# A change to a kernel

A Trainium2 kernel in raw Bass. Each change is traced through the code before it is run; then its result is given, and at the end why.

## The inputs

From the reference program:

~~~python
kernel_name = 'mk_adj_resnorm_d1_adj_r2_537992'
_drawn_inputs = setup_inputs
def setup_inputs(seed: int=0):
    np.random.seed(seed)
    _w = jnp.asarray
    def _rec_inputs():
        import jax
        import jax.numpy as jnp
        _gk = jax.random.key(seed)
        x = -0.0002422 + 1 * jax.random.normal(jax.random.fold_in(_gk, 1), (128, 128, 512), jnp.float32)
        _a = jax.random.bernoulli(jax.random.fold_in(_gk, 2), 0.125, (128, 128, 128))
        adj = _a.astype(jnp.int32)
        return (x, adj)
    x, adj = _rec_inputs()
    def _L0_gnn_setup():
        import jax, jax.numpy as jnp
        import numpy as np
        IN_DIM = 512
        OUT_DIM = 512
        BATCH = 128
        NUM_OBJS = 100
        key = jax.random.key(seed)
        k1, k2, k3, k4, k5 = jax.random.split(key, 5)
        stdv = 1.0 / np.sqrt(OUT_DIM)
        feature = jax.random.normal(k1, (BATCH, NUM_OBJS, IN_DIM), dtype=jnp.float32)
        graph = jax.random.randint(k2, (BATCH, NUM_OBJS, NUM_OBJS), 0, 2, dtype=jnp.int32)
        weight = jax.random.uniform(k3, (IN_DIM, OUT_DIM), dtype=jnp.float32, minval=-stdv, maxval=stdv)
        wq = jax.random.uniform(k4, (IN_DIM, OUT_DIM), dtype=jnp.float32, minval=-stdv, maxval=stdv)
        wk = jax.random.uniform(k5, (IN_DIM, OUT_DIM), dtype=jnp.float32, minval=-stdv, maxval=stdv)
        return {'feature': feature, 'graph': graph, 'weight': weight, 'wq': wq, 'wk': wk}
    _L0_gnn_all = _L0_gnn_setup()
    _L0_gnn_in = {k: v for k, v in _L0_gnn_all.items() if k in ('weight', 'wq', 'wk')}
    del _L0_gnn_all
    return {'x': x, 'adj': adj, 'L0_gnn_weight': _L0_gnn_in['weight'], 'L0_gnn_wq': _L0_gnn_in['wq'], 'L0_gnn_wk': _L0_gnn_in['wk']}
def setup_inputs(seed=0):
    import zlib
    import numpy as np
    out = dict(_drawn_inputs(seed))
    spreads = {}
    factors = {}
    for name, (base, spread) in spreads.items():
        noise = np.random.default_rng([zlib.crc32(name.encode()), seed]).standard_normal(out[name].shape)
        drawn = base * np.exp(spread * noise) if base else spread * noise
        out[name] = jnp.asarray(drawn.astype(out[name].dtype))
    for name, factor in factors.items():
        out[name] = (out[name] * factor).astype(out[name].dtype)
    return out
~~~

## The kernel

This version passes the check below.

~~~python
from contextlib import ExitStack
import concourse.bass as bass
from concourse import mybir
F32 = mybir.dt.float32
F32R = mybir.dt.float32r
I32 = mybir.dt.int32
ALU = mybir.AluOpType
ACT = mybir.ActivationFunctionType
AX_X = mybir.AxisListType.X
P = 128
G = 4
BANK = 512
EPS = 1e-5
def graph_attention_layernorm(nc, xt, x, adjt, w, wqt, wkt, out):
    groups, _, chunks, cols = xt.shape
    nodes = x.shape[1]
    d = x.shape[2]
    assert nodes == P and chunks * P == d == BANK and cols == G * nodes and G == chunks == 4
    assert groups % 2 == 0 and groups >= 6
    last_group = groups - 1
    half = (d + nodes) // 2
    w_tail = half - nodes
    v_from = BANK - half
    alpha_from = v_from + d
    x_g = x.rearrange("(g b) n d -> g n b d", b=G)
    out_g = out.rearrange("(g b) n d -> g n b d", b=G)
    ctx = ExitStack()
    with ctx:
        def sb(name, shape, dt=F32):
            return ctx.enter_context(nc.sbuf_tensor(name, shape, dt))
        def sem(name):
            return ctx.enter_context(nc.semaphore(name))
        w_raw = sb("w_raw", [P, chunks, d])
        wqt_raw = sb("wqt_raw", [P, chunks, d])
        wkt_raw = sb("wkt_raw", [P, chunks, d])
        m_hi = sb("m_hi", [P, chunks, d], F32R)
        m_lo = sb("m_lo", [P, chunks, d], F32R)
        w_hi = sb("w_hi", [P, chunks, half], F32R)
        w_lo = sb("w_lo", [P, chunks, half], F32R)
        wy_hi = sb("wy_hi", [P, chunks, G, half], F32R)
        wy_lo = sb("wy_lo", [P, chunks, G, half], F32R)
        xt_in = [sb(f"xt_in{s}", [P, chunks, cols]) for s in range(2)]
        xt_hi = [sb(f"xt_hi{s}", [P, chunks, cols], F32R) for s in range(2)]
        xt_lo = [sb(f"xt_lo{s}", [P, chunks, cols], F32R) for s in range(2)]
        x_in = [sb(f"x_in{s}", [P, G, d]) for s in range(2)]
        adj_in = [sb(f"adj_in{s}", [P, cols], I32) for s in range(2)]
        result = x_in
        v_hi = sb("v_hi", [P, G, d], F32R)
        v_lo = sb("v_lo", [P, G, d], F32R)
        masked = sb("masked", [P, cols])
        shifted = sb("shifted", [P, cols])
        expd = sb("expd", [P, cols])
        prob = sb("prob", [P, cols])
        p_hi = sb("p_hi", [P, cols], F32R)
        p_lo = sb("p_lo", [P, cols], F32R)
        row_max = sb("row_max", [P, G])
        row_sum = sb("row_sum", [P, G])
        row_inv = sb("row_inv", [P, G])
        stats = sb("stats", [P, G, 6])
        mean_gap, mean_sum, square_sum = sb("mean_gap", [P, G]), sb("mean_sum", [P, G]), sb("square_sum", [P, G])
        gap_term, square_term = sb("gap_term", [P, G]), sb("square_term", [P, G])
        mean = sb("mean", [P, G])
        var_eps = sb("var_eps", [P, G])
        minus_half = sb("minus_half", [P, G])
        rstd = sb("rstd", [P, G])
        wq_hi, wq_lo, wk_hi, wk_lo = v_hi, v_lo, xt_hi[1], xt_lo[1]
        pair = [ctx.enter_context(nc.psum_tensor(f"pair{i}", [P, 2 * BANK], F32)) for i in range(4)]
        bank = [pair[i // 2][:, (i % 2) * BANK:(i % 2 + 1) * BANK] for i in range(8)]
        v_of = [pair[b][:, v_from:alpha_from] for b in range(G)]
        alpha_of = [pair[b][:, alpha_from:alpha_from + nodes] for b in range(G)]
        def attended(g_is_last, b):
            return bank[b if g_is_last else 4 + b]
        wqk_loaded = [sem(f"wqk_loaded{o}") for o in range(chunks)]
        w_loaded = sem("w_loaded")
        xt_loaded = [sem(f"xt_loaded{s}") for s in range(2)]
        x_loaded = [sem(f"x_loaded{s}") for s in range(2)]
        adj_loaded = [sem(f"adj_loaded{s}") for s in range(2)]
        stored = [sem(f"stored{s}") for s in range(2)]
        m_done = sem("m_done")
        yt_done = sem("yt_done")
        v_done = sem("v_done")
        attn_done = sem("attn_done")
        wqk_hi_done = sem("wqk_hi_done")
        m_hi_done, w_hi_done = sem("m_hi_done"), sem("w_hi_done")
        xt_hi_done = sem("xt_hi_done")
        y_hi_done = sem("y_hi_done")
        v_hi_done = sem("v_hi_done")
        exp_done = sem("exp_done")
        p_hi_done = sem("p_hi_done")
        wqk_split, m_split, w_split = sem("wqk_split"), sem("m_split"), sem("w_split")
        xt_split = sem("xt_split")
        y_split = sem("y_split")
        v_split = sem("v_split")
        masked_done = sem("masked_done")
        max_done, clamp_done, shift_done = sem("max_done"), sem("clamp_done"), sem("shift_done")
        sum_done, inv_done, prob_done, p_split = (
            sem("sum_done"), sem("inv_done"), sem("prob_done"), sem("p_split"))
        residual_done = sem("residual_done")
        stats_done = sem("stats_done")
        halves_added, terms_done, var_done, normalised = (
            sem("halves_added"), sem("terms_done"), sem("var_done"), sem("normalised"))
        half_set, rstd_done = sem("half_set"), sem("rstd_done")
        softmax_parts = [(0, 3), (3, 4)]
        norm_parts = [(0, 2), (2, 3), (3, 4)]
        block = ctx.enter_context(nc.Block())
        def load_qk_weights(queue, o):
            queue.dma_start(wqt_raw[:, o, :], wqt[:, o, :]).then_inc(wqk_loaded[o], 16)
            queue.dma_start(wkt_raw[:, o, :], wkt[:, o, :]).then_inc(wqk_loaded[o], 16)
        @block.sync
        def _(sp):
            def load_xt(g, s):
                sp.dma_start(xt_in[s][:, :, :], xt[g, :, :, :]).then_inc(xt_loaded[s], 16)
            def load_adj(g, s):
                sp.dma_start(adj_in[s][:, :], adjt[g, :, :]).then_inc(adj_loaded[s], 16)
            def load_x(g, s):
                sp.dma_start(x_in[s][:, :, :], x_g[g, :, :, :]).then_inc(x_loaded[s], 16)
            def group(g, s, use, next_xt=True):
                sp.wait_ge(masked_done, (g + 1) * G)
                load_adj(g + 2, s)
                if next_xt:
                    sp.wait_ge(xt_split, (g + 2) * chunks)
                    load_xt(g + 3, 1 - s)
                sp.wait_ge(normalised, g + 1)
                sp.dma_start(out_g[g, :, :, :], result[s][:, :, :]).then_inc(stored[s], 16)
                sp.wait_ge(stored[s], use * 16)
                load_x(g + 2, s)
            for o in range(0, chunks, 2):
                load_qk_weights(sp, o)
            sp.dma_start(w_raw[:, :, :], w).then_inc(w_loaded, 16)
            load_xt(1, 1)
            load_adj(0, 0)
            load_x(0, 0)
            load_adj(1, 1)
            load_x(1, 1)
            sp.wait_ge(xt_split, chunks)
            load_xt(2, 0)
            with sp.Fori(0, groups // 2 - 2) as r:
                group(r * 2, 0, r + 1)
                group(r * 2 + 1, 1, r + 1)
            group(last_group - 3, 0, groups // 2 - 1)
            group(last_group - 2, 1, groups // 2 - 1, next_xt=False)
            sp.wait_ge(normalised, last_group)
            sp.dma_start(out_g[last_group - 1, :, :, :], result[0][:, :, :]).then_inc(stored[0], 16)
            for n, (b0, b1) in enumerate(norm_parts):
                sp.wait_ge(normalised, last_group + n + 1)
                sp.dma_start(out_g[last_group, :, b0:b1, :], result[1][:, b0:b1, :]).then_inc(stored[1], 16)
            sp.wait_ge(stored[0], groups // 2 * 16)
            sp.wait_ge(stored[1], (groups // 2 - 1 + len(norm_parts)) * 16)
        @block.tensor
        def _(pe):
            for o in range(chunks):
                pe.wait_ge(wqk_split, 2 * (o + 1))
                for i in range(chunks):
                    c = slice(i * P, (i + 1) * P)
                    terms = [(wq_hi, wk_hi), (wq_hi, wk_lo), (wq_lo, wk_hi)]
                    for n, (q, k) in enumerate(terms):
                        last = nc.tensor.matmul(bank[4 + i], q[:, o, c], k[:, o, :], start=o == n == 0,
                                                stop=o == chunks - 1 and n == len(terms) - 1)
                    if o == chunks - 1:
                        last.then_inc(m_done, 1)
            pe.wait_ge(m_split, chunks)
            def attend(b, last_one=False):
                c = slice(b * P, (b + 1) * P)
                terms = [(p_hi, v_hi), (p_hi, v_lo), (p_lo, v_hi)]
                for n, (p, v) in enumerate(terms):
                    last = nc.tensor.matmul(attended(last_one, b), p[:, c], v[:, b, :],
                                            start=n == 0, stop=n == len(terms) - 1)
                last.then_inc(attn_done, 1)
            def group(g, s, first=False):
                hi, lo = xt_hi[s], xt_lo[s]
                pe.wait_ge(xt_split, (g + 1) * chunks)
                for j in range(chunks):
                    if not first and j in (0, 2):
                        pe.wait_ge(masked_done, (g - 1) * G + j // 2 + 1)
                    c = slice(j * P, (j + 1) * P)
                    for i in range(chunks):
                        terms = [(m_hi, hi), (m_hi, lo), (m_lo, hi)]
                        for n, (m, t) in enumerate(terms):
                            last = nc.tensor.matmul(bank[j], m[:, i, c], t[:, i, :], start=i == n == 0,
                                                    stop=i == chunks - 1 and n == len(terms) - 1)
                    last.then_inc(yt_done, 1)
                if not first:
                    pe.wait_ge(p_split, g)
                    for b in range(G):
                        attend(b)
                pe.wait_ge(y_split, (g + 1) * chunks)
                if first:
                    pe.wait_ge(w_split, 2)
                for b in range(G):
                    if not first and b >= 2:
                        pe.wait_ge(residual_done, (g - 1) * G + (b - 1) * 2)
                    c = slice(b * P, (b + 1) * P)
                    for i in range(chunks):
                        terms = [(hi, w_hi, wy_hi), (hi, w_lo, wy_lo), (lo, w_hi, wy_hi)]
                        for n, (t, wn, wyn) in enumerate(terms):
                            first_term, last_term = i == n == 0, i == chunks - 1 and n == len(terms) - 1
                            nc.tensor.matmul(pair[b][:, v_from:BANK], t[:, i, c], wn[:, i, :],
                                             start=first_term, stop=last_term)
                            last = nc.tensor.matmul(pair[b][:, BANK:BANK + half], t[:, i, c], wyn[:, i, b, :],
                                                    start=first_term, stop=last_term)
                    last.then_inc(v_done, 1)
            group(0, 0, first=True)
            with pe.Fori(0, groups // 2 - 1) as r:
                group(r * 2 + 1, 1)
                group(r * 2 + 2, 0)
            group(last_group, 1)
            for n, (b0, b1) in enumerate(softmax_parts):
                pe.wait_ge(p_split, last_group + n + 1)
                for b in range(b0, b1):
                    attend(b, last_one=True)
        @block.scalar
        def _(act):
            for o in range(1, chunks, 2):
                load_qk_weights(act, o)
            act.dma_start(xt_in[0][:, :, :], xt[0, :, :, :]).then_inc(xt_loaded[0], 16)
            for o in range(chunks):
                act.wait_ge(wqk_loaded[o], 32)
                nc.scalar.copy(wq_hi[:, o, :], wqt_raw[:, o, :]).then_inc(wqk_hi_done, 1)
                nc.scalar.copy(wk_hi[:, o, :], wkt_raw[:, o, :]).then_inc(wqk_hi_done, 1)
            def split_xt(s, i):
                nc.scalar.copy(xt_hi[s][:, i, :], xt_in[s][:, i, :]).then_inc(xt_hi_done, 1)
            act.wait_ge(xt_loaded[0], 16)
            for i in range(chunks):
                split_xt(0, i)
            for i in range(chunks):
                act.wait_ge(m_done, i + 1)
                nc.scalar.copy(m_hi[:, i, :], bank[4 + i]).then_inc(m_hi_done, 1)
            act.wait_ge(w_loaded, 16)
            nc.scalar.copy(w_hi[:, :, :], w_raw[:, :, 0:half]).then_inc(w_hi_done, 1)
            for b in range(G):
                nc.scalar.copy(wy_hi[:, :, b, 0:w_tail], w_raw[:, :, half:d]).then_inc(w_hi_done, 1)
            def exponent(n, b0, b1):
                c = slice(b0 * P, b1 * P)
                act.wait_ge(shift_done, n)
                nc.scalar.activation(expd[:, c], shifted[:, c], ACT.Exp).then_inc(exp_done, 1)
            def split_p(n, b0, b1):
                c = slice(b0 * P, b1 * P)
                act.wait_ge(prob_done, n)
                nc.scalar.copy(p_hi[:, c], prob[:, c]).then_inc(p_hi_done, 1)
            def split_y(g, j):
                act.wait_ge(yt_done, g * chunks + j + 1)
                nc.scalar.copy(wy_hi[:, j, :, w_tail:half],
                               bank[j].rearrange("p (b n) -> p b n", b=G)).then_inc(y_hi_done, 1)
            def split_v(g, b):
                act.wait_ge(v_done, g * G + b + 1)
                nc.scalar.copy(v_hi[:, b, :], v_of[b]).then_inc(v_hi_done, 1)
            def group(g, s, use_next, first=False, last=False):
                if not last:
                    act.wait_ge(xt_loaded[1 - s], use_next * 16)
                    split_xt(1 - s, 0)
                    split_xt(1 - s, 1)
                split_y(g, 0)
                if not first:
                    exponent(g, 0, G)
                if not last:
                    split_xt(1 - s, 2)
                split_y(g, 1)
                if not first:
                    split_p(g, 0, G)
                if not last:
                    split_xt(1 - s, 3)
                split_y(g, 2)
                split_y(g, 3)
                for b in range(G):
                    if last and b == G - 1:
                        exponent(groups, *softmax_parts[0])
                        split_p(groups, *softmax_parts[0])
                    split_v(g, b)
            group(0, 0, 1, first=True)
            with act.Fori(0, groups // 2 - 1) as r:
                group(r * 2 + 1, 1, r + 2)
                group(r * 2 + 2, 0, r + 2)
            group(last_group, 1, 0, last=True)
            exponent(groups + 1, *softmax_parts[1])
            split_p(groups + 1, *softmax_parts[1])
        @block.vector
        def _(dve):
            def split(lo, whole, hi):
                return nc.vector.tensor_tensor(lo, whole, hi.bitcast(F32), ALU.subtract)
            def split_xt(g, s, i):
                dve.wait_ge(xt_hi_done, g * chunks + i + 1)
                split(xt_lo[s][:, i, :], xt_in[s][:, i, :], xt_hi[s][:, i, :]).then_inc(xt_split, 1)
            for o in range(chunks):
                for n, (lo, whole, hi) in enumerate([(wq_lo, wqt_raw, wq_hi), (wk_lo, wkt_raw, wk_hi)]):
                    dve.wait_ge(wqk_hi_done, 2 * o + n + 1)
                    split(lo[:, o, :], whole[:, o, :], hi[:, o, :]).then_inc(wqk_split, 1)
            for i in range(chunks):
                split_xt(0, 0, i)
            for i in range(chunks):
                dve.wait_ge(m_hi_done, i + 1)
                split(m_lo[:, i, :], bank[4 + i], m_hi[:, i, :]).then_inc(m_split, 1)
            dve.wait_ge(w_hi_done, 1)
            split(w_lo[:, :, :], w_raw[:, :, 0:half], w_hi[:, :, :]).then_inc(w_split, 1)
            for b in range(G):
                dve.wait_ge(w_hi_done, b + 2)
                last_split = split(wy_lo[:, :, b, 0:w_tail], w_raw[:, :, half:d], wy_hi[:, :, b, 0:w_tail])
            last_split.then_inc(w_split, 1)
            def split_y(g, j):
                dve.wait_ge(y_hi_done, g * chunks + j + 1)
                split(wy_lo[:, j, :, w_tail:half], bank[j].rearrange("p (b n) -> p b n", b=G),
                      wy_hi[:, j, :, w_tail:half]).then_inc(y_split, 1)
            def split_v_and_mask(g, s, b):
                dve.wait_ge(v_hi_done, g * G + b + 1)
                split(v_lo[:, b, :], v_of[b], v_hi[:, b, :]).then_inc(v_split, 1)
                c = slice(b * P, (b + 1) * P)
                nc.vector.scalar_tensor_tensor(out=masked[:, c], in0=adj_in[s][:, c], scalar=0.0,
                                               in1=alpha_of[b], op0=ALU.not_equal,
                                               op1=ALU.mult).then_inc(masked_done, 1)
            def by_batch(t, b0, b1):
                return t[:, b0 * P:b1 * P].rearrange("p (b n) -> p b n", b=b1 - b0)
            def over_n(t, b0, b1):
                return t[:, b0:b1].unsqueeze(2).to_broadcast([P, b1 - b0, nodes])
            def shift(n, masked_by, b0, b1):
                dve.wait_ge(masked_done, masked_by)
                nc.vector.reduce_max(row_max[:, b0:b1], by_batch(masked, b0, b1), AX_X).then_inc(max_done, 1)
                dve.wait_ge(max_done, n)
                nc.vector.tensor_scalar(row_max[:, b0:b1], row_max[:, b0:b1], 0.0, None,
                                        ALU.max).then_inc(clamp_done, 1)
                dve.wait_ge(clamp_done, n)
                nc.vector.scalar_tensor_tensor(out=by_batch(shifted, b0, b1), in0=by_batch(masked, b0, b1),
                                               scalar=0.0, in1=over_n(row_max, b0, b1), op0=ALU.max,
                                               op1=ALU.subtract).then_inc(shift_done, 1)
            def divide(n, b0, b1):
                dve.wait_ge(exp_done, n)
                nc.vector.reduce_sum(row_sum[:, b0:b1], by_batch(expd, b0, b1), AX_X).then_inc(sum_done, 1)
                dve.wait_ge(sum_done, n)
                nc.vector.reciprocal(row_inv[:, b0:b1], row_sum[:, b0:b1]).then_inc(inv_done, 1)
                dve.wait_ge(inv_done, n)
                nc.vector.tensor_tensor(by_batch(prob, b0, b1), by_batch(expd, b0, b1),
                                        over_n(row_inv, b0, b1), ALU.mult).then_inc(prob_done, 1)
            def split_p(n, b0, b1):
                c = slice(b0 * P, b1 * P)
                dve.wait_ge(p_hi_done, n)
                split(p_lo[:, c], prob[:, c], p_hi[:, c]).then_inc(p_split, 1)
            def residual(g, s, b, last_one):
                dve.wait_ge(attn_done, g * G + b + 1)
                nc.vector.tensor_tensor(x_in[s][:, b, :], attended(last_one, b), x_in[s][:, b, :],
                                        ALU.add).then_inc(residual_done, 1)
            def statistics(g, s, b):
                dve.wait_ge(residual_done, g * G + b + 1)
                nc.vector.bn_stats(stats[:, b, :], x_in[s][:, b, :]).then_inc(stats_done, 1)
            def moments(g, n, s, b0, b1, last_one=False):
                residual(g, s, b0, last_one)
                for b in range(b0 + 1, b1):
                    residual(g, s, b, last_one)
                    statistics(g, s, b - 1)
                statistics(g, s, b1 - 1)
                c = slice(b0, b1)
                mean_even, mean_odd = stats[:, c, 1], stats[:, c, 4]
                dve.wait_ge(stats_done, g * G + b1)
                nc.vector.tensor_tensor(mean_gap[:, c], mean_even, mean_odd, ALU.subtract)
                nc.vector.tensor_tensor(mean_sum[:, c], mean_even, mean_odd, ALU.add)
                nc.vector.tensor_tensor(square_sum[:, c], stats[:, c, 2], stats[:, c, 5],
                                        ALU.add).then_inc(halves_added, 1)
                dve.wait_ge(halves_added, n)
                nc.vector.scalar_tensor_tensor(out=gap_term[:, c], in0=mean_gap[:, c], scalar=0.25,
                                               in1=mean_gap[:, c], op0=ALU.mult, op1=ALU.mult)
                nc.vector.tensor_scalar(mean[:, c], mean_sum[:, c], 0.5, None, ALU.mult)
                nc.vector.tensor_scalar(square_term[:, c], square_sum[:, c], 1.0 / d, EPS, ALU.mult,
                                        ALU.add).then_inc(terms_done, 1)
                dve.wait_ge(terms_done, n)
                nc.vector.tensor_tensor(var_eps[:, c], square_term[:, c], gap_term[:, c],
                                        ALU.add).then_inc(var_done, 1)
            def normalise(n, s, b0, b1):
                dve.wait_ge(rstd_done, n)
                for b in range(b0, b1):
                    last = nc.vector.tensor_scalar(result[s][:, b, :], x_in[s][:, b, :],
                                                   mean[:, b:b + 1], rstd[:, b:b + 1],
                                                   ALU.subtract, ALU.mult)
                last.then_inc(normalised, 1)
            def group(g, s, use, first=False, last=False):
                use_before = use if s == 1 else use - 1
                if not first:
                    split_v_and_mask(g - 1, 1 - s, G - 1)
                    shift(g, g * G, 0, G)
                split_y(g, 0)
                if not first:
                    divide(g, 0, G)
                split_y(g, 1)
                if not first:
                    split_p(g, 0, G)
                split_y(g, 2)
                if not last:
                    split_xt(g + 1, 1 - s, 0)
                    split_xt(g + 1, 1 - s, 1)
                split_y(g, 3)
                if not first:
                    dve.wait_ge(x_loaded[1 - s], use_before * 16)
                    moments(g - 1, g, 1 - s, 0, G)
                dve.wait_ge(adj_loaded[s], use * 16)
                split_v_and_mask(g, s, 0)
                if not last:
                    split_xt(g + 1, 1 - s, 2)
                    split_xt(g + 1, 1 - s, 3)
                if not first:
                    normalise(g, 1 - s, 0, G)
                split_v_and_mask(g, s, 1)
                split_v_and_mask(g, s, 2)
            group(0, 0, 1, first=True)
            with dve.Fori(0, groups // 2 - 1) as r:
                group(r * 2 + 1, 1, r + 1)
                group(r * 2 + 2, 0, r + 2)
            group(last_group, 1, groups // 2, last=True)
            for n, part in enumerate(softmax_parts):
                if n == 1:
                    split_v_and_mask(last_group, 1, G - 1)
                shift(groups + n, last_group * G + part[1], *part)
                divide(groups + n, *part)
                split_p(groups + n, *part)
            dve.wait_ge(x_loaded[1], groups // 2 * 16)
            for n, part in enumerate(norm_parts):
                moments(last_group, groups + n, 1, *part, last_one=True)
                normalise(groups + n, 1, *part)
        @block.gpsimd
        def _(pool):
            nc.gpsimd.memset(minus_half[:, :], -0.5).then_inc(half_set, 1)
            pool.wait_ge(half_set, 1)
            def root(n, b0, b1):
                c = slice(b0, b1)
                pool.wait_ge(var_done, n)
                nc.gpsimd.tensor_tensor(rstd[:, c], var_eps[:, c], minus_half[:, c], ALU.pow).then_inc(rstd_done, 1)
            with pool.Fori(0, groups - 1) as g:
                root(g + 1, 0, G)
            for n, part in enumerate(norm_parts):
                root(groups + n, *part)
def kernel(x, adj, L0_gnn_weight, L0_gnn_wq, L0_gnn_wk):
    import numpy as np
    import concourse.bacc as bacc
    from concourse.bass_utils import run_bass_kernel_spmd
    x, adj = np.asarray(x), np.asarray(adj)
    batch, nodes, d = x.shape
    groups, chunks = batch // G, d // P
    def rows_in_chunks(m):
        m = np.asarray(m)
        return np.ascontiguousarray(m.reshape(chunks, P, m.shape[1]).transpose(1, 0, 2))
    arrays = {
        "xt": np.ascontiguousarray(x.reshape(groups, G, nodes, chunks, P).transpose(0, 4, 3, 1, 2)
                                   ).reshape(groups, P, chunks, G * nodes),
        "x": np.ascontiguousarray(x),
        "adjt": np.ascontiguousarray(adj.reshape(groups, G, nodes, nodes).transpose(0, 3, 1, 2)
                                     ).reshape(groups, nodes, G * nodes),
        "w": rows_in_chunks(L0_gnn_weight),
        "wqt": rows_in_chunks(np.asarray(L0_gnn_wq).T),
        "wkt": rows_in_chunks(np.asarray(L0_gnn_wk).T),
    }
    nc = bacc.Bacc("TRN2", target_bir_lowering=False, num_devices=1)
    args = {k: nc.dram_tensor(f"in_{k}", a.shape, mybir.dt.from_np(a.dtype), kind="ExternalInput").ap()
            for k, a in arrays.items()}
    out = nc.dram_tensor("out_y", x.shape, F32, kind="ExternalOutput").ap()
    graph_attention_layernorm(nc, **args, out=out)
    r = run_bass_kernel_spmd(nc, [{f"in_{k}": a for k, a in arrays.items()}], core_ids=[0])
    return r.results[0]["out_y"]
~~~

## The check

Each version is built for the chip and then run in the instruction-level simulator with its race detector on. The run must end, and the outputs must be finite and agree with the reference within bounds. A version can fail by a data race, a semaphore race, a deadlock, NaN or inf, wrong values, a read of memory that it has not written, or a refusal by the build. The simulator fills memory that was never written with NaN and refuses most reads of bytes that still belong to an earlier tile.

## Change 1, to the kernel above

~~~diff
--- before.py
+++ after.py
@@ -59,10 +59,12 @@
         stats = sb("stats", [P, G, 6])
         mean_gap, mean_sum, square_sum = sb("mean_gap", [P, G]), sb("mean_sum", [P, G]), sb("square_sum", [P, G])
         gap_term, square_term = sb("gap_term", [P, G]), sb("square_term", [P, G])
-        mean = sb("mean", [P, G])
+        minus_mean = sb("minus_mean", [P, G])
         var_eps = sb("var_eps", [P, G])
         minus_half = sb("minus_half", [P, G])
         rstd = sb("rstd", [P, G])
+        offset = sb("offset", [P, G])
+        ignored = sb("ignored", [P, G])
         wq_hi, wq_lo, wk_hi, wk_lo = v_hi, v_lo, xt_hi[1], xt_lo[1]
         pair = [ctx.enter_context(nc.psum_tensor(f"pair{i}", [P, 2 * BANK], F32)) for i in range(4)]
         bank = [pair[i // 2][:, (i % 2) * BANK:(i % 2 + 1) * BANK] for i in range(8)]
@@ -79,33 +81,33 @@
         m_done = sem("m_done")
         yt_done = sem("yt_done")
         v_done = sem("v_done")
+        v_head_done = sem("v_head_done")
         attn_done = sem("attn_done")
         wqk_hi_done = sem("wqk_hi_done")
         m_hi_done, w_hi_done = sem("m_hi_done"), sem("w_hi_done")
         xt_hi_done = sem("xt_hi_done")
         y_hi_done = sem("y_hi_done")
         v_hi_done = sem("v_hi_done")
+        v_head_hi_done = sem("v_head_hi_done")
         exp_done = sem("exp_done")
         p_hi_done = sem("p_hi_done")
+        normalised = sem("normalised")
         wqk_split, m_split, w_split = sem("wqk_split"), sem("m_split"), sem("w_split")
         xt_split = sem("xt_split")
         y_split = sem("y_split")
         v_split = sem("v_split")
+        v_head_split = sem("v_head_split")
         masked_done = sem("masked_done")
         max_done, clamp_done, shift_done = sem("max_done"), sem("clamp_done"), sem("shift_done")
         sum_done, inv_done, prob_done, p_split = (
             sem("sum_done"), sem("inv_done"), sem("prob_done"), sem("p_split"))
         residual_done = sem("residual_done")
         stats_done = sem("stats_done")
-        halves_added, terms_done, var_done, normalised = (
-            sem("halves_added"), sem("terms_done"), sem("var_done"), sem("normalised"))
-        half_set, rstd_done = sem("half_set"), sem("rstd_done")
-        softmax_parts = [(0, 3), (3, 4)]
+        halves_added, terms_done, var_done = sem("halves_added"), sem("terms_done"), sem("var_done")
+        half_set, rstd_done, offset_done = sem("half_set"), sem("rstd_done"), sem("offset_done")
+        softmax_parts = [(0, 2), (2, 4)]
         norm_parts = [(0, 2), (2, 3), (3, 4)]
         block = ctx.enter_context(nc.Block())
-        def load_qk_weights(queue, o):
-            queue.dma_start(wqt_raw[:, o, :], wqt[:, o, :]).then_inc(wqk_loaded[o], 16)
-            queue.dma_start(wkt_raw[:, o, :], wkt[:, o, :]).then_inc(wqk_loaded[o], 16)
         @block.sync
         def _(sp):
             def load_xt(g, s):
@@ -124,8 +126,8 @@
                 sp.dma_start(out_g[g, :, :, :], result[s][:, :, :]).then_inc(stored[s], 16)
                 sp.wait_ge(stored[s], use * 16)
                 load_x(g + 2, s)
-            for o in range(0, chunks, 2):
-                load_qk_weights(sp, o)
+            for o in range(chunks):
+                sp.dma_start(wqt_raw[:, o, :], wqt[:, o, :]).then_inc(wqk_loaded[o], 16)
             sp.dma_start(w_raw[:, :, :], w).then_inc(w_loaded, 16)
             load_xt(1, 1)
             load_adj(0, 0)
@@ -158,7 +160,6 @@
                                                 stop=o == chunks - 1 and n == len(terms) - 1)
                     if o == chunks - 1:
                         last.then_inc(m_done, 1)
-            pe.wait_ge(m_split, chunks)
             def attend(b, last_one=False):
                 c = slice(b * P, (b + 1) * P)
                 terms = [(p_hi, v_hi), (p_hi, v_lo), (p_lo, v_hi)]
@@ -166,7 +167,7 @@
                     last = nc.tensor.matmul(attended(last_one, b), p[:, c], v[:, b, :],
                                             start=n == 0, stop=n == len(terms) - 1)
                 last.then_inc(attn_done, 1)
-            def group(g, s, first=False):
+            def group(g, s, first=False, last_one=False):
                 hi, lo = xt_hi[s], xt_lo[s]
                 pe.wait_ge(xt_split, (g + 1) * chunks)
                 for j in range(chunks):
@@ -174,6 +175,8 @@
                         pe.wait_ge(masked_done, (g - 1) * G + j // 2 + 1)
                     c = slice(j * P, (j + 1) * P)
                     for i in range(chunks):
+                        if first and j == 0:
+                            pe.wait_ge(m_split, i + 1)
                         terms = [(m_hi, hi), (m_hi, lo), (m_lo, hi)]
                         for n, (m, t) in enumerate(terms):
                             last = nc.tensor.matmul(bank[j], m[:, i, c], t[:, i, :], start=i == n == 0,
@@ -183,36 +186,57 @@
                     pe.wait_ge(p_split, g)
                     for b in range(G):
                         attend(b)
-                pe.wait_ge(y_split, (g + 1) * chunks)
+                def head(b, i):
+                    return (pair[b][:, v_from:BANK],
+                            [(hi, w_hi[:, i, :]), (hi, w_lo[:, i, :]), (lo, w_hi[:, i, :])])
+                def tail(b, i):
+                    return (pair[b][:, BANK:BANK + half],
+                            [(hi, wy_hi[:, i, b, :]), (hi, wy_lo[:, i, b, :]), (lo, wy_hi[:, i, b, :])])
+                def multiply(b, halves):
+                    for i in range(chunks):
+                        if first and b == 0:
+                            pe.wait_ge(y_split, max(i + 1, 2))
+                        for n in range(3):
+                            for columns in halves:
+                                to, terms = columns(b, i)
+                                t, wy = terms[n]
+                                last = nc.tensor.matmul(to, t[:, i, b * P:(b + 1) * P], wy, start=i == n == 0,
+                                                        stop=i == chunks - 1 and n == 2)
+                    return last
                 if first:
                     pe.wait_ge(w_split, 2)
+                else:
+                    pe.wait_ge(y_split, (g + 1) * chunks)
                 for b in range(G):
                     if not first and b >= 2:
                         pe.wait_ge(residual_done, (g - 1) * G + (b - 1) * 2)
-                    c = slice(b * P, (b + 1) * P)
-                    for i in range(chunks):
-                        terms = [(hi, w_hi, wy_hi), (hi, w_lo, wy_lo), (lo, w_hi, wy_hi)]
-                        for n, (t, wn, wyn) in enumerate(terms):
-                            first_term, last_term = i == n == 0, i == chunks - 1 and n == len(terms) - 1
-                            nc.tensor.matmul(pair[b][:, v_from:BANK], t[:, i, c], wn[:, i, :],
-                                             start=first_term, stop=last_term)
-                            last = nc.tensor.matmul(pair[b][:, BANK:BANK + half], t[:, i, c], wyn[:, i, b, :],
-                                                    start=first_term, stop=last_term)
-                    last.then_inc(v_done, 1)
+                    multiply(b, [tail] if last_one else [head, tail]).then_inc(v_done, 1)
+                if last_one:
+                    for b in range(G + 1):
+                        if b < G:
+                            multiply(b, [head]).then_inc(v_head_done, 1)
+                        if b >= 1:
+                            n = [b0 <= b - 1 < b1 for b0, b1 in softmax_parts].index(True)
+                            pe.wait_ge(p_split, last_group + n + 1)
+                            pe.wait_ge(v_head_split, b)
+                            attend(b - 1, last_one=True)
+            group(0, 0, first=True)
+            with pe.Fori(0, groups // 2 - 1) as r:
+                group(r * 2 + 1, 1)
+                group(r * 2 + 2, 0)
+            group(last_group, 1, last_one=True)
             group(0, 0, first=True)
             with pe.Fori(0, groups // 2 - 1) as r:
                 group(r * 2 + 1, 1)
                 group(r * 2 + 2, 0)
             group(last_group, 1)
-            for n, (b0, b1) in enumerate(softmax_parts):
-                pe.wait_ge(p_split, last_group + n + 1)
-                for b in range(b0, b1):
-                    attend(b, last_one=True)
         @block.scalar
         def _(act):
-            for o in range(1, chunks, 2):
-                load_qk_weights(act, o)
+            for o in range(chunks):
+                act.dma_start(wkt_raw[:, o, :], wkt[:, o, :]).then_inc(wqk_loaded[o], 16)
             act.dma_start(xt_in[0][:, :, :], xt[0, :, :, :]).then_inc(xt_loaded[0], 16)
+            act.wait_ge(half_set, 1)
+            nc.scalar.activation(ignored[:, :], minus_half[:, :], ACT.Exp)
             for o in range(chunks):
                 act.wait_ge(wqk_loaded[o], 32)
                 nc.scalar.copy(wq_hi[:, o, :], wqt_raw[:, o, :]).then_inc(wqk_hi_done, 1)
@@ -244,6 +268,19 @@
             def split_v(g, b):
                 act.wait_ge(v_done, g * G + b + 1)
                 nc.scalar.copy(v_hi[:, b, :], v_of[b]).then_inc(v_hi_done, 1)
+            def split_v_tail(g, b):
+                act.wait_ge(v_done, g * G + b + 1)
+                nc.scalar.copy(v_hi[:, b, half:d], pair[b][:, BANK:BANK + w_tail]).then_inc(v_hi_done, 1)
+            def split_v_head(b):
+                act.wait_ge(v_head_done, b + 1)
+                nc.scalar.copy(v_hi[:, b, 0:half], pair[b][:, v_from:BANK]).then_inc(v_head_hi_done, 1)
+            def normalise(n, s, b0, b1, ends=True):
+                act.wait_ge(offset_done, n)
+                for b in range(b0, b1):
+                    last = nc.scalar.activation(result[s][:, b, :], x_in[s][:, b, :], ACT.Identity,
+                                                bias=offset[:, b:b + 1], scale=rstd[:, b:b + 1])
+                if ends:
+                    last.then_inc(normalised, 1)
             def group(g, s, use_next, first=False, last=False):
                 if not last:
                     act.wait_ge(xt_loaded[1 - s], use_next * 16)
@@ -261,18 +298,36 @@
                     split_xt(1 - s, 3)
                 split_y(g, 2)
                 split_y(g, 3)
-                for b in range(G):
-                    if last and b == G - 1:
-                        exponent(groups, *softmax_parts[0])
-                        split_p(groups, *softmax_parts[0])
-                    split_v(g, b)
+                if last:
+                    return
+                split_v(g, 0)
+                if not first:
+                    normalise(g, 1 - s, 0, 2, ends=False)
+                split_v(g, 1)
+                if not first:
+                    normalise(g, 1 - s, 2, G)
+                split_v(g, 2)
+                split_v(g, 3)
             group(0, 0, 1, first=True)
             with act.Fori(0, groups // 2 - 1) as r:
                 group(r * 2 + 1, 1, r + 2)
                 group(r * 2 + 2, 0, r + 2)
             group(last_group, 1, 0, last=True)
+            for b in range(3):
+                split_v_tail(last_group, b)
+            exponent(groups, *softmax_parts[0])
+            split_v_tail(last_group, 3)
+            normalise(last_group, 0, 0, 2, ends=False)
+            split_p(groups, *softmax_parts[0])
+            split_v_head(0)
             exponent(groups + 1, *softmax_parts[1])
+            split_v_head(1)
             split_p(groups + 1, *softmax_parts[1])
+            normalise(last_group, 0, 2, G)
+            split_v_head(2)
+            split_v_head(3)
+            for n, part in enumerate(norm_parts):
+                normalise(groups + n, 1, *part)
         @block.vector
         def _(dve):
             def split(lo, whole, hi):
@@ -302,10 +357,19 @@
             def split_v_and_mask(g, s, b):
                 dve.wait_ge(v_hi_done, g * G + b + 1)
                 split(v_lo[:, b, :], v_of[b], v_hi[:, b, :]).then_inc(v_split, 1)
+                mask(s, b)
+            def mask(s, b):
                 c = slice(b * P, (b + 1) * P)
                 nc.vector.scalar_tensor_tensor(out=masked[:, c], in0=adj_in[s][:, c], scalar=0.0,
                                                in1=alpha_of[b], op0=ALU.not_equal,
                                                op1=ALU.mult).then_inc(masked_done, 1)
+            def split_v_tail_and_mask(b):
+                dve.wait_ge(v_hi_done, last_group * G + b + 1)
+                split(v_lo[:, b, half:d], pair[b][:, BANK:BANK + w_tail], v_hi[:, b, half:d]).then_inc(v_split, 1)
+                mask(1, b)
+            def split_v_head(b):
+                dve.wait_ge(v_head_hi_done, b + 1)
+                split(v_lo[:, b, 0:half], pair[b][:, v_from:BANK], v_hi[:, b, 0:half]).then_inc(v_head_split, 1)
             def by_batch(t, b0, b1):
                 return t[:, b0 * P:b1 * P].rearrange("p (b n) -> p b n", b=b1 - b0)
             def over_n(t, b0, b1):
@@ -355,19 +419,12 @@
                 dve.wait_ge(halves_added, n)
                 nc.vector.scalar_tensor_tensor(out=gap_term[:, c], in0=mean_gap[:, c], scalar=0.25,
                                                in1=mean_gap[:, c], op0=ALU.mult, op1=ALU.mult)
-                nc.vector.tensor_scalar(mean[:, c], mean_sum[:, c], 0.5, None, ALU.mult)
+                nc.vector.tensor_scalar(minus_mean[:, c], mean_sum[:, c], -0.5, None, ALU.mult)
                 nc.vector.tensor_scalar(square_term[:, c], square_sum[:, c], 1.0 / d, EPS, ALU.mult,
                                         ALU.add).then_inc(terms_done, 1)
                 dve.wait_ge(terms_done, n)
                 nc.vector.tensor_tensor(var_eps[:, c], square_term[:, c], gap_term[:, c],
                                         ALU.add).then_inc(var_done, 1)
-            def normalise(n, s, b0, b1):
-                dve.wait_ge(rstd_done, n)
-                for b in range(b0, b1):
-                    last = nc.vector.tensor_scalar(result[s][:, b, :], x_in[s][:, b, :],
-                                                   mean[:, b:b + 1], rstd[:, b:b + 1],
-                                                   ALU.subtract, ALU.mult)
-                last.then_inc(normalised, 1)
             def group(g, s, use, first=False, last=False):
                 use_before = use if s == 1 else use - 1
                 if not first:
@@ -388,12 +445,11 @@
                     dve.wait_ge(x_loaded[1 - s], use_before * 16)
                     moments(g - 1, g, 1 - s, 0, G)
                 dve.wait_ge(adj_loaded[s], use * 16)
+                if last:
+                    return
                 split_v_and_mask(g, s, 0)
-                if not last:
-                    split_xt(g + 1, 1 - s, 2)
-                    split_xt(g + 1, 1 - s, 3)
-                if not first:
-                    normalise(g, 1 - s, 0, G)
+                split_xt(g + 1, 1 - s, 2)
+                split_xt(g + 1, 1 - s, 3)
                 split_v_and_mask(g, s, 1)
                 split_v_and_mask(g, s, 2)
             group(0, 0, 1, first=True)
@@ -401,16 +457,25 @@
                 group(r * 2 + 1, 1, r + 1)
                 group(r * 2 + 2, 0, r + 2)
             group(last_group, 1, groups // 2, last=True)
-            for n, part in enumerate(softmax_parts):
-                if n == 1:
-                    split_v_and_mask(last_group, 1, G - 1)
-                shift(groups + n, last_group * G + part[1], *part)
-                divide(groups + n, *part)
-                split_p(groups + n, *part)
+            first_softmax, second_softmax = softmax_parts
+            split_v_tail_and_mask(0)
+            split_v_tail_and_mask(1)
+            shift(groups, last_group * G + 2, *first_softmax)
+            split_v_tail_and_mask(2)
+            divide(groups, *first_softmax)
+            split_v_tail_and_mask(3)
+            shift(groups + 1, groups * G, *second_softmax)
+            split_p(groups, *first_softmax)
+            split_v_head(0)
+            divide(groups + 1, *second_softmax)
+            split_v_head(1)
+            split_p(groups + 1, *second_softmax)
+            split_v_head(2)
             dve.wait_ge(x_loaded[1], groups // 2 * 16)
             for n, part in enumerate(norm_parts):
                 moments(last_group, groups + n, 1, *part, last_one=True)
-                normalise(groups + n, 1, *part)
+                if n == 0:
+                    split_v_head(3)
         @block.gpsimd
         def _(pool):
             nc.gpsimd.memset(minus_half[:, :], -0.5).then_inc(half_set, 1)
@@ -419,6 +484,8 @@
                 c = slice(b0, b1)
                 pool.wait_ge(var_done, n)
                 nc.gpsimd.tensor_tensor(rstd[:, c], var_eps[:, c], minus_half[:, c], ALU.pow).then_inc(rstd_done, 1)
+                pool.wait_ge(rstd_done, n)
+                nc.gpsimd.tensor_tensor(offset[:, c], minus_mean[:, c], rstd[:, c], ALU.mult).then_inc(offset_done, 1)
             with pool.Fori(0, groups - 1) as g:
                 root(g + 1, 0, G)
             for n, part in enumerate(norm_parts):
~~~

### Trace

1. The hunks in order.
 - Allocations: `mean` becomes `minus_mean`; `offset` and `ignored` ([P, G]) are new.
 - Semaphores: `v_head_done`, `v_head_hi_done`, `v_head_split`, `offset_done` are new; `softmax_parts` becomes (0,2),(2,4).
 - SP and ACT: SP loads all `wqt`, ACT all `wkt`, both counting on `wqk_loaded[o]`.
 - PE: the `m_split` and first `y_split` waits move into chunk loops; `multiply` splits V into head and tail columns; a `last_one` ending uses banks 0–7; four driver statements are added ahead of the four old ones.
 - ACT: a dummy Exp, `split_v_tail`, `split_v_head`, `normalise` and a new ending.
 - DVE: `normalise` goes; tail and head splits and a new ending come.
 - Pool: `offset` product after `rstd`.

2. Loads. `act.wait_ge(wqk_loaded[o], 32)` needs both 16s, and only two DMAs count there, so 32 means both have landed. The dummy Exp waits on `half_set` and reads `minus_half`, written by the memset; `ignored` is never read. The SBUF data grows by 32 bytes a partition. These close.

3. Sizes: half = 320, w_tail = 192, v_from = 192, alpha_from = 704. Head is `pair[b]` columns 192:512 (bank 2b), tail 512:832 (bank 2b+1): V tail in 512:704, alpha in 704:832. Each matmul stays in one bank, and the widths 320 match `w_hi` and `wy_hi`.

4. First group. M sits in banks 4–7 and Y goes to banks 0–3. At j=0 chunk i waits `m_split` i+1, which covers `m_hi` and `m_lo` for that chunk; j=1..3 come after all four. For V of b=0, `max(i + 1, 2)` holds until Y in banks 0 and 1 has been read; i=3 waits 4, before b=1 touches banks 2 and 3. This closes on `pe.wait_ge(y_split, max(i + 1, 2))`.

5. Steady groups. Is ACT's `normalise` ordered with the rest? For g=1: DVE runs `moments(0, 1, 0, 0, 4)` to `var_done` 1, Pool raises `rstd_done` 1, waits, writes `offset`, raises `offset_done` 1, and ACT waits for 1. `rstd` is ready earlier by Pool's own wait. ACT overwrites `x_in[0]` after the statistics have read it, then raises `normalised` to 1, for which SP's store waits. In group 2 the moments follow `split_y(2, 3)`, which waits ACT copies issued after that normalise, so `offset` and `minus_mean` are not overwritten early. `normalised` reaches 30 after group 30.

6. Deadlock in the steady loop? ACT's `normalise(g, ...)` follows `split_v(g, 0)`. The DVE moments need `attn_done` and `x_loaded`, neither behind that normalise of the same group; PE's V for b≥2 needs `residual_done`, raised inside moments. No cycle.

7. The last group, first PE run (g=31). Tails go to banks 1, 3, 5, 7 after `y_split` 128, with b=2 and 3 waiting `residual_done` 122 and 124, so old attention in banks 4–7 has been read. `head(0)` goes to bank 0. ACT copies tails 0–2, exponent 32, tail 3, half of normalise 31, `split_p(32)`, head 0, exponent 33, head 1, `split_p(33)`, rest of normalise (`normalised` 31), heads 2, 3. DVE: mask 0, 1, shift 32, mask 2, divide 32, mask 3, shift 33, split_p 32, head 0, divide 33, head 1, split_p 33, head 2. Each ACT wait is met by a DVE step that stands before the DVE wait on that ACT step.

8. PE's ending: head 0; head 1, attend 0 into bank 0 after `p_split` 32 and `v_head_split` 1; head 2, attend 1 into bank 1 (alpha of b=0, masked before `p_split` 32); head 3, attend 2 into bank 2 after `v_head_split` 3 (head of b=1 read); attend 3 into bank 3 after `v_head_split` 4. DVE's `split_v_head(3)` comes after moments of part (0,2), which needs `attn_done` 126, that is attends 0 and 1 only. No cycle. `attn_done`: 31 × 4 + 4 = 128. This ending alone is ordered.

9. Pool's final roots: root 32 writes `offset[0:2]` after `var_done` 32, which follows `p_split` 32 and so ACT's `split_p(32)`, issued after the ACT reads of those columns. Root 33 writes `offset[2:3]` after residual 2, hence after `v_head_split` 3, which follows ACT's remaining normalise. This closes.

10. The PE driver lines. The diff adds `group(0, 0, first=True)`, the `pe.Fori` loop and `group(last_group, 1, last_one=True)`. Directly below, as context and not removed, stand `group(0, 0, first=True)`, the same loop and `group(last_group, 1)`. Only the old attend loop after them was deleted. So PE runs all 32 groups and then all 32 again. Does anything hold the second run?

11. Waits of the second run. Group 0 waits `xt_split` 4 and `m_split` 1..4; `xt_split` stands at 128 and `m_split` at 4, and none is ever cleared. For `first` the `masked_done` wait is skipped. The later waits (among them `y_split` at most 128, `p_split` at most 31, `residual_done` at most 124, `masked_done` at most 122) also ask for values that were reached in the first run. No hang follows, but no order with new DVE work follows either.

12. What it overwrites. After attend 3, second group 0 writes `bank[0]` (12 matmuls), `bank[1]`, `bank[2]`, `bank[3]`. DVE still has `residual(31, 1, 2)` and `residual(31, 1, 3)`, which read `attended(True, b)` = `bank[2]` and `bank[3]`. PE's last wait on DVE is `v_head_split` 4, raised by `split_v_head(3)`, which precedes `moments` of parts (2,3) and (3,4). The latter waits `attn_done` 128, raised by attend 3 itself, so it runs after that point, with the second group 0 already free to run.

13. Could a later wait close it? The second writes into banks 2 and 3 would need `residual_done` 127 and 128; PE waits for no value above 124 in the printed lines. The pair PE write / DVE read on bank 3, same partitions, is unordered on every schedule. The Trainium skill's PSUM page says the chip neither arbitrates nor stalls such a pair: two engines on one bank and quadrant at once collide, so software must order them.

14. Timing. 24 matmuls stand before bank 2 and 36 before bank 3 in the second run, so DVE's reads may well finish first and the values may come out right. That is luck of speed, not an order; a race detector looks for the missing order.

15. Semaphore side. The second run raises `yt_done`, `v_done` and `attn_done` further, but all increments come from PE's in-order stream and the awaited values (128) are already reached by the first run. So no wait is first met by a second-run increment.

16. Weighing. The first run, the split ending and the moved normalise hold together. The duplicated PE sequence writes banks 2 and 3 with no order against the last residual reads. Wrong values or a bank collision would be consequences of that same race on a bad schedule; no deadlock appears. The forecast is a data race on PSUM.

Verdict before the run: it fails with a data race (chance of passing: 7 in 100).

### Result

The version failed with a data race.

~~~text
PsumBankConflict: PSUM bank conflict (core 0): PE WRITE(pair1) and the earlier DVE READ(pair1) both use PSUM bank 2, partitions 0-31, and nothing orders them: the earlier instruction is DVE instruction #1241 and engine PE is only synchronized with DVE instructions through #1240.
Prior Instruction I-2192 : DVE TensorTensor wait:S[attn_done]>=127 out=[dt.float32@x_in1_set+1024:[[2048, 128], [1, 512]]] in=[dt.float32@pair1_set:[[1024, 128], [1, 512]], dt.float32@x_in1_set+1024:[[2048, 128], [1, 512]]] op=AluOpType.add  update:S[residual_done]++1
Current Instruction I-940 :  PE Matmult out=[dt.float32@pair1_set:[[1024, 128], [1, 512]]] in=[dt.float32r@xt_hi0_set:[[2048, 128], [1, 512]], dt.float32r@m_hi_set+256:[[2048, 128], [1, 128]]] start_tensor_calc=True stop_tensor_calc=False tile_size=(128, 128) tile_position=(0, 0) 
~~~

## Trying a fix

Step 12 found this fault. The message's DVE add waits `attn_done` 127, so it is `residual(31, 1, 2)` on bank 2; the PE write reads `m_hi` from column 256, so it is j=2 of the second `group(0, 0, first=True)`. The four old driver statements must go.

~~~diff
--- before.py
+++ after.py
@@ -226,9 +226,4 @@
                 group(r * 2 + 2, 0)
             group(last_group, 1, last_one=True)
-            group(0, 0, first=True)
-            with pe.Fori(0, groups // 2 - 1) as r:
-                group(r * 2 + 1, 1)
-                group(r * 2 + 2, 0)
-            group(last_group, 1)
         @block.scalar
         def _(act):
~~~

PE now ends with attend 3 into bank 3, so no PE write can follow the last residual reads. Every wait elsewhere asks for at most what one run raises: `yt_done`, `v_done` and `attn_done` reach 128, and `v_head_done` reaches 4. No space is added. The remaining risk is a second fault behind the first, in the head and tail ending or the reuse of `offset`; both recount as ordered, so a pass is likely. Chance of passing: 94 in 100.

The patched version passed the check.

The run confirms that without the repeated driver lines nothing else fails; the patched version was not run on a chip. The patch cures the fault and gives up no part of the change: PE runs the groups once, with the split ending intact. The cause's "The four old driver statements must go" miscounts: five lines go, the `with` line and four `group` calls. Its "no PE write can follow the last residual reads" holds only bank by bank: attend 3 has no order with `residual(31, 1, 2)`, but it writes bank 3 and that residual reads bank 2.

## Why change 1 failed

The rule comes from the message and from the Trainium skill's PSUM page: accesses of two engines to one bank and quadrant must be ordered. Before the change `attend(b, last_one=True)` was PE's last write to each of banks 0 to 3, and that bank's residual read waits for it through `attn_done`. On a chip an overlap would raise `PSUM_COLLISION` and mostly give the reader wrong data, and a late read would get what the repeated groups wrote instead of attention.

The trace in hindsight. The forecast was right. Steps 10 to 13 decided it: the repeated driver lines, the waits already met, and `bank[2]` rewritten while `residual(31, 1, 2)` is still due.

Step 1 miscounts: "four driver statements are added ahead of the four old ones" should read five lines ahead of five, the `with` line and four `group` calls in each set.

Step 7 is too broad in "Each ACT wait is met by a DVE step": `split_v_tail` and `split_v_head` wait for PE's `v_done` and `v_head_done`, and `normalise` waits for Pool's `offset_done`.

The patched version keeps the split ending of steps 7 to 9 and passed, so that ending is settled for the simulator.

To carry over. When a change moves or inserts an engine's driver calls, read the unchanged lines around the insertion as well. A sequence left in place runs again, and its waits for counts that were already reached pass at once. Its writes then still need an order after the reads that other engines have yet to make of the same bank and quadrant.
